# A change to a kernel

A Trainium2 kernel in raw Bass. Each change is traced through the code before it is run; then its result is given, and at the end why.

## The inputs

From the reference program:

~~~python
kernel_name = 'mk_prb_d1_jaxref_r8_91dd50'
~~~

The reference program's inputs, by name, type and shape:

~~~text
L0_attn_u: float32 [8, 512, 128]
L0_attn_W_in: float32 [128, 812]
L0_attn_W_out: float32 [256, 128]
L0_attn_dt_bias: float32 [4]
L0_attn_B_bias: float32 [4, 128]
L0_attn_C_bias: float32 [4, 128]
L0_attn_B_norm_w: float32 [128]
L0_attn_C_norm_w: float32 [128]
L0_attn_D: float32 [4]
L0_ffn_w_router: float32 [8, 128]
L0_ffn_w_up: float32 [8, 512, 128]
L0_ffn_b_up: float32 [8, 512]
L0_ffn_w_down: float32 [8, 128, 512]
L0_ffn_b_down: float32 [8, 128]
~~~

## The kernel

This version passes the check below. Parts that the changes do not touch are left out, as marked.

~~~python
import math
from contextlib import ExitStack
import concourse.bass as bass
from concourse import mybir
ALU = mybir.AluOpType
ACT = mybir.ActivationFunctionType
AX_X = mybir.AxisListType.X
F32 = mybir.dt.float32
F16 = mybir.dt.float16
I32 = mybir.dt.int32
P = 128
B, L, DM = 8, 512, 128
T = B * L // P
TB = L // P
NH, HD = 4, 64
DI = NH * HD
NA = 32
NE = 8
U = 512
UC = U // P
RB = 2 * P
XB = 2 * B * L // RB + NE
XBPAD = XB + 4
XT, XPAD = XB * RB // P, XBPAD * RB // P
BP1 = 4
EPS = 1e-5
A_FLOOR = 1e-4
C_B, C_C, C_UB, C_UC, C_DT, C_A, C_TRAP, C_ANG, C_RT = 0, 128, 256, 260, 264, 268, 272, 276, 308
NP1 = C_RT + NE
NP2 = 2 * DI
TWO_PI_HI = 6.28125
TWO_PI_LO = 2 * math.pi - TWO_PI_HI
NEVER = -1e30
R_DIFF, R_CHOSEN, R_ALL = 12, 13, 35
ROUND = 1.5 * 2.0 ** 23
def build(nc, x, w_in, cols, rows, w_out, w_up, b_up, w_dn, b_dn, out):
    xv = x.rearrange("(b t p) d -> b p t d", t=TB, p=P)
# ... lines 38 to 41 left out
    with ExitStack() as ctx:
# ... lines 43 to 46 left out
        bank = [ctx.enter_context(nc.psum_tensor(f"bank{n}", [P, 512], F32)) for n in range(8)]
        ident = sb("ident", [P, P])
        upper = sb("upper", [P, P])
        ones = sb("ones", [P, P])
# ... lines 51 to 53 left out
        before = sb("before", [P, P])
# ... lines 55 to 74 left out
        nw = rowp[:, 0:2 * P]
# ... lines 76 to 80 left out
        x_all = sb("x_all", [P, T * P])
        xh = sb("xh", [P, (T + 1) * P], F16)
        xl = sb("xl", [P, (T + 1) * P], F16)
        proj = sb("proj", [P, (T + 1) * NP1 + 2 * P])
        cs = sb("cs", [P, (T + 1) * 2 * P])
# ... lines 86 to 89 left out
        bc0 = sb("bc0", [P, T])
        r_bc = sb("r_bc", [P, 2, T + 2])
        r_t = sb("r_t", [P, 2, T + 2])
        TH = T * NH
        dt_all, adt, beta, omega, gg = (sb(n, [P, TH + NH]) for n in ("dt_all", "adt", "beta", "omega", "gg"))
# ... lines 95 to 102 left out
        sidx = sb("sidx", [P, 2, 4], I32)
        junk = sb("junk", [P, 2, P])
        bcn = sb("bcn", [P, 2 * P])
        kq = sb("kq", [P, 2, 2 * NH * P])
        rp = sb("rp", [P, 4, 2 * NH * NA])
# ... lines 108 to 114 stand in the diff
        mm = sb("mm", [P, NH * P])
        zt = sb("zt", [P, DI])
        xs_raw = sb("xs_raw", [P, 2, DI])
        sz = sb("sz", [P, 2, DI])
        xg = sb("xg", [P, 2, DI])
        xw = sb("xw", [P, 2, DI])
# ... lines 121 to 134 stand in the diff
        turned = bank[7][:, 0:RB].bitcast(F16)
        hf = sb("hf", [P, 2, 2 * RB])
        hh = sb("hh", [P, 2, 2, UC, RB], F16)
        yb = kq[:, 1, :].rearrange("p (b n) -> p b n", n=P)
        gb = [hf[:, q, :].rearrange("p (t k n) -> p t k n", t=2, k=2) for q in range(2)]
        hh32 = hh[:, :, :, :, :].rearrange("p a b c n -> p (a b c n)").bitcast(F32)
        stage = [hf[:, :, :].rearrange("p a n -> p (a n)"), hh32[:, 0:1024], hh32[:, 1024:2048], rp[:, :, :].rearrange("p a n -> p (a n)"), kq[:, 1, :]]
        NST = len(stage)
        y1, y2, y3, yg = (sb(n, [P, DI]) for n in ("y1", "y2", "y3", "yg"))
        ygt = sb("ygt", [P, DI])
        S = {n: sem(n) for n in (
# ... lines 146 to 161 stand in the diff
        el_in = [sem(f"el_in{n}") for n in range(TB)]
        block = ctx.enter_context(nc.Block())
        def tok(ap, n):
            return ap.unsqueeze(2).to_broadcast([P, NH, n])
# ... lines 166 to 174 left out
        def _(sp):
            sp.dma_start(wf[:, 0:2 * P], w_in[:, 0:2 * P]).then_inc(S["wf_in"], 16)
            sp.dma_start(wf[:, C_DT:], w_in[:, 2 * P:]).then_inc(S["wf_in"], 16)
            for b in range(B):
                sp.dma_start(x_all[:, b * 512:(b + 1) * 512].rearrange("p (t d) -> p t d", t=TB), xv[b]).then_inc(S["x_in"], 16)
            sp.wait_ge(S["zeros"], 1)
            sp.dma_start(xg_dram.rearrange("(c p r) d -> p c (r d)", p=P, r=4), zeros.unsqueeze(1).to_broadcast([P, XPAD // 4, 8 * P])
                         ).then_inc(S["xg_zeroed"], 16)
            sp.wait_ge(S["pads"], 1)
            sp.dma_start(ell_dram[TH:TH + TB * NH, :], zero4[:, :]).then_inc(S["pad_out"], 16)
            sp.wait_ge(S["ellt_sb"], 1)
            sp.dma_start(ell_dram[0:TH, :], ellt[:, :]).then_inc(S["ell_out"], 16)
            sp.wait_ge(S["ell_out"], 16)
            sp.wait_ge(S["pad_out"], 16)
            ell_t = ell_dram.rearrange("(t h) p -> t (h p)", h=NH)
            for j in range(TB):
                sp.dma_start(el[:, j, :], ell_t[j, :].partition_broadcast(P)).then_inc(el_in[j], 16)
            def prefetch(first, last):
                with sp.Fori(first, last) as i:
                    for j in range(TB):
                        sp.wait_ge(S["e_masked"], i * TB + (j + 1))
                        sp.dma_start(el[:, j, :], ell_t[bass.ds(i * TB + (TB + j), 1), :].rearrange("o n -> (o n)").partition_broadcast(P)
                                     ).then_inc(el_in[j], 16)
            def load_piece(n):
                src = w_up if n < TB else w_dn
                sp.dma_start(stage[n % NST], src[:, (n % TB) * 1024:(n % TB + 1) * 1024]).then_inc(w_raw[n % NST], 16)
            for n in range(3):
                load_piece(n)
            prefetch(0, BP1)
            for n in range(3, 2 * TB):
                if n < NST:
                    sp.wait_ge(S["intra_mm"], BP1 * TB + 1)
                    sp.wait_ge(S["kq_ready"], BP1 * TB + 1)
                else:
                    sp.wait_ge(S["wx_lo"], n - NST + 1)
# ... lines 210 to 212 left out
            sp.wait_ge(S["sent"], BP1 * TB + 2)
            sp.wait_ge(S["wx_lo"], 2 * TB)
            for g in range(2):
                sp.dma_start(xgb[:, 4 * g:4 * g + 4, :], xgv[g]).then_inc(S[f"xg_in{g}"], 16)
            with sp.Fori(0, XT // 8) as i:
                for g in range(2):
                    sp.wait_ge(S["x_t"], i * 4 + (2 * g + 2))
                    sp.dma_start(xgb[:, 4 * g:4 * g + 4, :], xgv[bass.ds(i * 2 + (2 + g), 1)].rearrange("o p t d -> (o p) t d")).then_inc(S[f"xg_in{g}"], 16)
# ... lines 221 to 235 stand in the diff
                             ao_view[:, bass.ds(i * TB, TB), 0:P]).then_inc(S["stored"], 16)
            sp.wait_ge(S["stored"], 16 * B)
        @block.gpsimd
        def _(pool):
            pl = nc.gpsimd
            for name in ("xc_made", "y_out0", "y_out1"):
                pool.sem_inc(S[name], 1)
            for name in ("gelu", "y_copied", "rows_low", "y_a"):
                pool.sem_inc(S[name], 1)
            pool.sem_inc(S["down_mm"], 2)
            pool.sem_inc(S["combine2"], 3)
            pool.sem_inc(S["sent"], 2)
            pl.memset(ident[:, :], 0.0).then_inc(S["const_zero"], 1)
            pl.memset(upper[:, :], 1.0).then_inc(S["const_zero"], 1)
            pl.memset(shift[:, :], 0.0).then_inc(S["const_zero"], 1)
            pl.memset(wrap[:, :], 0.0).then_inc(S["const_zero"], 1)
            pl.memset(ones[:, :], 1.0).then_inc(S["const_zero"], 1)
            pool.wait_ge(S["const_zero"], 5)
            pl.affine_select(out=ident[:, :], in_=ident[:, :], compare_op=ALU.not_equal, fill=1.0, base=0,
# ... lines 255 to 261 left out
            pl.memset(zeros, 0.0).then_inc(S["zeros"], 1)
            pl.affine_select(out=before[:, :], in_=ones[:, :], compare_op=ALU.is_gt, fill=0.0, base=0,
                             pattern=[[1, P]], channel_multiplier=-1).then_inc(S["const_made"], 1)
            pl.iota(tile_row[:, :], pattern=[[1, XBPAD]], base=0, channel_multiplier=0, allow_small_or_imprecise_dtypes=True).then_inc(S["iotas"], 1)
            pl.iota(full_row[:, :], pattern=[[RB, T]], base=0, channel_multiplier=0, allow_small_or_imprecise_dtypes=True).then_inc(S["iotas"], 1)
            pl.iota(first_row[:, :], pattern=[[-1, NE]], base=NE, channel_multiplier=0, allow_small_or_imprecise_dtypes=True).then_inc(S["iotas"], 1)
            pool.wait_ge(S["const_made"], 5)
            pl.tensor_copy(ident16[:, :], ident[:, :]).then_inc(S["ident_low"], 1)
            pl.memset(sel[:, :], 0.0).then_inc(S["bd_made"], 1)
            pl.memset(bds[:, :], 0.0).then_inc(S["bd_made"], 1)
            pool.wait_ge(S["bd_made"], 2)
            for p in (0, 32):
                pl.memset(sel[p:p + 1, :], 1.0).then_inc(S["bd_made"], 1)
                pool.dma_start(bds[p:p + 1, :], b_dn.rearrange("(o n) -> o n", o=1)).then_inc(S["bd_in"], 16)
            pool.wait_ge(S["bd_made"], 4)
            pl.memset(zero4[:, :], 0.0).then_inc(S["pads"], 1)
            pl.memset(xh[:, T * P:], 0.0).then_inc(S["pads"], 1)
            pl.memset(xl[:, T * P:], 0.0).then_inc(S["pads"], 1)
            pl.memset(proj[:, T * NP1:], 0.0).then_inc(S["pads"], 1)
            pl.memset(cs[:, T * 2 * P:], 0.0).then_inc(S["pads"], 1)
            pl.memset(ss[:, :, T:], 0.0).then_inc(S["pads"], 1)
# ... lines 283 to 289 stand in the diff
            def recurrence(first, last, moves):
                with pool.Fori(first, last) as i:
                    for j in range(TB):
                        n = i * TB + j
                        if j in (1, 2):
                            pool.wait_ge(S["st_made"], i * 3 + j + 1)
                            pl.tensor_tensor(heads(std[:, :]), heads(st[:, (j - 1) % 2, :]), tok(cd[:, bass.ds(i * (TB * NH) + j * NH, NH)], HD), ALU.mult
                                             ).then_inc(S["st_decayed"], 1)
                        pool.wait_ge(S["e_exp"], n + 1)
                        pool.wait_ge(el_in[(j + 1) % TB], (i + (1 if j < TB - 1 else 2)) * 16)
                        pool.wait_ge(S["x_copied"], i * TB + (j + 1) + 1)
                        pl.tensor_tensor(heads(xc[:, j % 2, :]), heads(xs_raw[:, j % 2, :]), tok(coef[:, bass.ds(i * (TB * NH) + j * NH, NH)], HD), ALU.mult
                                         ).then_inc(S["xc_made"], 1)
# ... lines 303 to 308 stand in the diff
                    pool.sem_inc(S["sent"], 1)
                if j:
                    arrived(j - 1)
                pool.wait_ge(S["staged"], 2 * (i * TB + (j + 1)))
                pl.tensor_tensor(sx[:, j % 2, :, 1, :], junk[:, :, :], sx[:, j % 2, :, 0, :], ALU.subtract).then_inc(S["rows_low"], 1)
                pool.wait_ge(S["rows_low"], i * TB + (j + 2))
                pool.sem_inc(S["go"], 1)
# ... lines 316 to 321 left out
            def fetch_results(par, n):
                pool.wait_ge(S["idx_made"], n + 1)
                pool.wait_ge(S["combine2"], 2 * n + 1)
                pool.sem_inc(S["go"], 1)
                for t in range(2):
                    for k in range(2):
                        pool.indirect_dma_start(gb[par][:, t, k, :], None, yg_dram,
# ... lines 329 to 334 stand in the diff
                pool.wait_ge(S[f"y_out{g}"], 16 * (XT // 8) + 1)
            pool.wait_ge(S["h_lo"], 2 * (XB + 2))
            fetch_results(0, 0)
# ... lines 338 to 352 stand in the diff
            act.dma_start(bu[:, :], b_up).then_inc(S["bu_in"], 16)
            act.wait_ge(S["cross_mm"], 1)
            sc.copy(wf[:, C_UB:C_DT], bank[0][:, 0:2 * NH]).then_inc(S["cross_copied"], 1)
            sc.copy(kappa[:, :], bank[1][:, 0:NH]).then_inc(S["cross_copied"], 1)
            act.wait_ge(S["ln_chain"], 6)
            sc.activation(ln_t[:, :], ve[:, :], ACT.Sqrt).then_inc(S["ln_sqrt"], 1)
            def high(i, j):
                act.wait_ge(S["xn_t"], i * TB + (j + 1))
                sc.copy(xh[:, bass.ds(i * 512 + j * P, P)], bank[j % 2][:, 0:P]).then_inc(S["xh_made"], 1)
            def project_out(i, j):
                act.wait_ge(S["proj_mm"], i * TB + (j + 1))
                ps = bank[2 + j % 2]
                sc.copy(proj[:, bass.ds(i * (TB * NP1) + j * NP1, NP1)], ps[:, 0:NP1]).then_inc(S["proj_out"], 1)
                act.wait_ge(S["sq_done"], 2 * (i * TB + j) + 1)
                for c in range(2):
                    sc.activation(junk[:, c, :], ps[:, c * P:(c + 1) * P], ACT.Square,
                                  accum_out=ss[:, c, bass.ds(i * TB + j, 1)]).then_inc(S["sq_done"], 1)
            with act.Fori(0, B) as i:
# ... lines 371 to 376 left out
            sc.activation(r_t[:, :, :], ss[:, :, :], ACT.Sqrt).then_inc(S["small_act"], 1)
            act.wait_ge(S["small"], 4)
            sc.activation(e8[:, :, :], q8[:, :, :], ACT.Exp).then_inc(S["small_act"], 1)
            pr = proj[:, 0:T * NP1].rearrange("p (t n) -> p t n", t=T)
            trap = pr[:, :, C_TRAP:C_TRAP + NH]
            sc.activation(beta[:, 0:TH].rearrange("p (t h) -> p t h", h=NH), trap, ACT.Exp, scale=-1.0).then_inc(S["small_act"], 1)
            sc.activation(omega[:, 0:TH].rearrange("p (t h) -> p t h", h=NH), trap, ACT.Exp).then_inc(S["small_act"], 1)
            act.wait_ge(S["ell_mm"], 1)
            sc.copy(ell[:, 0:TH], bank[5][:, 0:TH]).then_inc(S["small_act"], 1)
            sc.activation(expell[:, 0:TH], bank[5][:, 0:TH], ACT.Exp).then_inc(S["small_act"], 1)
            sc.mul(nell[:, 0:TH], bank[5][:, 0:TH], -1.0).then_inc(S["small_act"], 1)
            sc.activation(cd[:, 0:TH], bank[6][:, 0:TH], ACT.Exp).then_inc(S["small_act"], 1)
            act.wait_ge(S["ellt_mm"], 1)
            sc.copy(ellt[:, :], bank[7][:, 0:P]).then_inc(S["ellt_sb"], 1)
            act.wait_ge(S["small"], 25)
            sc.activation(dece[:, :], dece[:, :], ACT.Exp).then_inc(S["small_act"], 1)
# ... lines 393 to 407 stand in the diff
                e.then_inc(S["e_exp"], 1)
            def norms(at, rb, rc):
                sc.activation(bcn[:, 0:P], proj[:, at(C_B)], ACT.Copy, scale=rb)
                sc.activation(bcn[:, P:], proj[:, at(C_C)], ACT.Copy, scale=rc).then_inc(S["b_norm"], 1)
            def zx_out(par, n):
                act.wait_ge(S["zx_mm"], n + 1)
                ps = bank[0]
                sc.activation(zt[:, :], ps[:, 0:DI], ACT.Tanh, scale=0.5).then_inc(S["z_tanh"], 1)
                sc.copy(xs_raw[:, par, :], ps[:, DI:2 * DI]).then_inc(S["x_copied"], 1)
            def kq_out(n):
                act.wait_ge(S["kq_tr"], n + 1)
                sc.copy(kqt[:, 0, :], bank[2][:, :]).then_inc(S["kt_copied"], 1)
                sc.copy(kqt[:, 1, :], bank[3][:, :]).then_inc(S["qt_copied"], 1)
            act.wait_ge(S["small"], 40)
            norms(lambda c: slice(c, c + P), r_bc[:, 0, 0:1], r_bc[:, 1, 0:1])
            act.wait_ge(S["e_masked"], 1)
# ... lines 424 to 429 left out
            def recurrence(first, last, moves):
              with act.Fori(first, last) as i:
                for j in range(TB):
                    t, nxt = i * TB + j, i * TB + (j + 1)
                    if j:
                        act.wait_ge(S["inter_mm"], i * 3 + j)
                        act.wait_ge(S["y_b"], t + 1)
# ... lines 437 to 441 left out
                    act.wait_ge(S["sz_made"], nxt + 1)
                    act.wait_ge(S["xg_made"], t + 1)
                    act.wait_ge(S["xw_made"], t + 1)
# ... lines 445 to 457 left out
            def stage_rows(i, j):
                act.wait_ge(S["sent"], i * TB + (j + 1))
                act.wait_ge(S["rows_low"], i * TB + (j + 1))
                for t in range(2):
                    n = i * 8 + (2 * j + t)
                    sc.activation(junk[:, t, :], x_all[:, bass.ds(n * P, P)], ACT.Identity,
                                  bias=nmr[:, bass.ds(n, 1)], scale=rstd[:, bass.ds(n, 1)]).then_inc(S["rows_made"], 1)
# ... lines 465 to 470 left out
            def stage_places(i, j):
                i = i - BP1
                act.wait_ge(gath[j % 2], i * 128 + (64 * (j // 2) + 64))
                for t in range(2):
                    n = i * 8 + (2 * j + t)
                    sc.activation(x_all[:, bass.ds(n * P, P)], gb[j % 2][:, t, 0, :], ACT.Copy, scale=gate[:, 0, bass.ds(n, 1)]).then_inc(S["combine1"], 1)
                places((j + 1) % 2, i * TB + (j + 1), bass.ds(i * 16 + (j + 1) * 4, 4))
            recurrence(0, BP1, stage_rows)
            act.wait_ge(S["sent"], BP1 * TB + 2)
            for n in range(2 * TB):
                act.wait_ge(w_raw[n % NST], 16 * (n // NST + 1))
                sc.copy(piece(n, 0), by_chunk(stage[n % NST])).then_inc(S["wx_hi"], 1)
            def copy_rows(par, n):
                act.wait_ge(S["x_t"], n + 1)
                sc.copy(xgt[:, par, :, :], turned.rearrange("p (q n) -> p q n", q=2)).then_inc(S["xg_copied"], 1)
            def gelus(par, n, b):
                for half in range(2):
# ... lines 488 to 490 left out
                    for c in range(UC // 2):
                        g = sc.activation(hf[:, half, c * RB:(c + 1) * RB], up_banks[par][half][:, c * RB:(c + 1) * RB], ACT.Gelu,
                                          bias=bu[:, 2 * half + c:][:, bass.ds(b, 1)])
# ... lines 494 to 502 left out
            with act.Fori(0, XB // 8) as i:
                for k in range(8):
                    copy_rows((k + 1) % 2, i * 8 + (k + 3))
                    at = bias_at(bass.ds(i * 8 + (k + 2), 1))
                    act.wait_ge(S["down_mm"], i * 8 + (k + 3))
                    sc.copy(y1[:, :].rearrange("p (t n) -> p t n", t=2), bank[1][:, :].rearrange("p (t q n) -> p t q n", t=2, q=2)[:, :, 1, :]).then_inc(S["y_lo"], 1)
                    gelus(k % 2, i * 8 + (k + 2), at)
            places(0, 0, slice(0, 4))
            recurrence(BP1, B, stage_places)
# ... lines 512 to 519 stand in the diff
            v.tensor_tensor(cross[:, 2 * NH:], bb_t, cb_t, ALU.mult).then_inc(S["cross_made"], 1)
            dve.wait_ge(S["wf_in"], 32)
            dve.wait_ge(S["cross_copied"], 1)
            v.tensor_copy(wh[:, :], wf[:, :]).then_inc(S["w_hi"], 1)
            dve.wait_ge(S["w_hi"], 1)
            v.tensor_tensor(wl[:, :], wf[:, :], wh[:, :], ALU.subtract).then_inc(S["w_lo"], 1)
            dve.wait_ge(S["rows_in"], 16)
# ... lines 527 to 530 left out
            dve.wait_ge(S["x_in"], 16 * B)
            with dve.Fori(0, B) as i:
                for j in range(TB):
                    v.bn_stats(stats[:, bass.ds(i * 24 + j * 6, 6)], x_all[:, bass.ds(i * 512 + j * P, P)]).then_inc(S["stats_done"], 1)
# ... lines 535 to 538 left out
            v.tensor_tensor(nmr[:, :], me, mo, ALU.subtract).then_inc(S["ln_chain"], 1)
# ... lines 540 to 558 left out
            dve.wait_ge(S["ln_chain"], 12)
            def normalise(i, j):
                v.tensor_scalar(xn[:, j, :], x_all[:, bass.ds(i * 512 + j * P, P)], rstd[:, bass.ds(i * TB + j, 1)], nmr[:, bass.ds(i * TB + j, 1)],
                                ALU.mult, ALU.add).then_inc(S["xn_made"], 1)
            def low(i, j):
# ... lines 564 to 591 stand in the diff
                count[0] += 1
                return count[0]
            def after(n):
                dve.wait_ge(S["small"], n)
            dve.wait_ge(S["pads"], 15)
            dve.wait_ge(S["b8"], 2)
            dve.wait_ge(S["sq_done"], 2 * T + 1)
            pr = proj[:, 0:T * NP1].rearrange("p (t n) -> p t n", t=T)
            n = step(v.tensor_scalar(ss[:, :, :], ss[:, :, :], 1.0 / P, EPS, ALU.mult, ALU.add))
            n = step(v.tensor_tensor(v8[:, :, :], pr[:, :, C_DT:C_DT + 2 * NH], bias8[:, :].unsqueeze(1).to_broadcast([P, T, 2 * NH]), ALU.add))
# ... lines 602 to 714 left out
            rstep(v.tensor_tensor(tmp.rearrange("p t e -> p (t e)").rearrange("p (e t) -> p e t", e=NE), ut[:, :, T - 1:T].to_broadcast([P, NE, T]),
                                  full_row[:, :].unsqueeze(1).to_broadcast([P, NE, T]), ALU.is_gt))
            rstep(v.tensor_reduce(rt_tiles[:, :], tmp.rearrange("p t e -> p (t e)").rearrange("p (e t) -> p e t", e=NE), AX_X, ALU.add))
            rstep(v.tensor_tensor_scan(rt_end[:, :], ones[:, 0:NE], rt_tiles[:, :], 0.0, ALU.mult, ALU.add))
            rstep(v.tensor_tensor(rt_start[:, :], rt_end[:, :], rt_tiles[:, :], ALU.subtract))
            te_ = rp[:, :, :].rearrange("p a n -> p (a n)")[:, 0:XBPAD * NE].rearrange("p (s e) -> p s e", e=NE)
            rstep(v.tensor_tensor(te_, tile_row[:, :].unsqueeze(2).to_broadcast([P, XBPAD, NE]), rt_end[:, :].unsqueeze(1).to_broadcast([P, XBPAD, NE]), ALU.is_ge))
            ts_ = rp[:, :, :].rearrange("p a n -> p (a n)")[:, XBPAD * NE:XBPAD * (NE + 1)]
            rstep(v.tensor_reduce(ts_, te_, AX_X, ALU.add))
            rstep(v.tensor_scalar(tile_expert[:, :], ts_, NE - 1.0, float(U), ALU.min, ALU.mult))
            rstep(v.tensor_scalar(tile_bias[:, :], ts_, NE - 1.0, float(UC), ALU.min, ALU.mult))
            rstep(v.tensor_tensor(cnt[:, :], upto[:, :], cnt[:, :], ALU.subtract))
            rstep(v.scalar_tensor_tensor(out=et, in0=rt_start[:, :].unsqueeze(2).to_broadcast([P, NE, T]), scalar=float(RB), in1=et, op0=ALU.mult, op1=ALU.add))
            rstep(v.tensor_tensor(lg2, bank[2][:, 0:T * NE].rearrange("p (t e) -> p t e", e=NE), cnt[:, :].rearrange("p (e t) -> p t e", e=NE), ALU.add))
            for k, oh in enumerate((oh1, oh2)):
# ... lines 730 to 757 stand in the diff
                k4 = kq[:, par, :].rearrange("p (q h n) -> p q h n", q=2, h=NH)
                b4 = kq_bias.rearrange("p (q h n) -> p q h n", q=2, h=NH)
                for q in range(2):
                    s = v.tensor_tensor(k4[:, q], bcn[:, q * P:(q + 1) * P].unsqueeze(1).to_broadcast([P, NH, P]), b4[:, q], ALU.add)
                    s.then_inc(S["kq_biased"], 1)
                dve.wait_ge(S["kq_biased"], 2 * n + 2)
                x1, x2 = k4[:, :, :, 0:NA], k4[:, :, :, NA:2 * NA]
                r = [rp[:, k, :].rearrange("p (q h n) -> p q h n", q=2, h=NH) for k in range(4)]
                c, s = (cv[:, k, :].rearrange("p (h n) -> p h n", h=NH).unsqueeze(1).to_broadcast([P, 2, NH, NA]) for k in range(2))
# ... lines 767 to 771 left out
                v.tensor_tensor(x1, r[0], r[1], ALU.subtract).then_inc(S["kq_first"], 1)
                v.tensor_tensor(x2, r[2], r[3], ALU.add).then_inc(S["kq_ready"], 1)
            dve.wait_ge(S["cos_made"], B + 1)
            rope(slice(0, 2 * P), 0, 0)
            def recurrence(first, last, extra):
              with dve.Fori(first, last) as i:
                for j in range(TB):
# ... lines 779 to 782 left out
                    dve.wait_ge(S["x_copied"], nxt + 1)
                    v.scalar_tensor_tensor(out=sz[:, par, :], in0=zt[:, :], scalar=1.0, in1=bank[0][:, 0:DI], op0=ALU.add, op1=ALU.mult).then_inc(S["sz_made"], 1)
                    xr = heads(xs_raw[:, par, :])
                    v.tensor_tensor(heads(xg[:, par, :]), xr, tok(gg[:, hs], HD), ALU.mult).then_inc(S["xg_made"], 1)
                    v.tensor_tensor(heads(xw[:, par, :]), xr, tok(ge[:, hs], HD), ALU.mult).then_inc(S["xw_made"], 1)
                    dve.wait_ge(S["w_mm"], i * 3 + min(j, 3) + 1)
                    rope(bass.ds((i * (TB * 2 * P) + (j + 1) * 2 * P), 2 * P), 1 - par, nxt)
                    dve.wait_ge(S["s_mm"], nxt)
                    dve.wait_ge(S["e_exp"], nxt + 1)
                    dve.wait_ge(S["intra_mm"], t + 1)
                    v.tensor_tensor(mm[:, :], bank[4][:, :], em[:, par, :], ALU.mult).then_inc(S["m_made"], 1)
                    if j < 3:
                        dve.wait_ge(S["w_mm"], i * 3 + (j + 1) + 1)
                        if j == 0:
                            v.tensor_copy(st[:, 0, :], bank[6][:, 0:DI]).then_inc(S["st_made"], 1)
                        else:
                            dve.wait_ge(S["st_decayed"], i * 2 + j)
                            v.tensor_tensor(st[:, j % 2, :], std[:, :], bank[6][:, 0:DI], ALU.add).then_inc(S["st_made"], 1)
# ... lines 801 to 803 left out
                        v.tensor_tensor(y2[:, :], bank[5][:, 0:DI], xc[:, par, :], ALU.add).then_inc(S["y_b"], 1)
# ... lines 805 to 808 left out
                        v.tensor_tensor(y2[:, :], y1[:, :], y3[:, :], ALU.add).then_inc(S["y_b"], 1)
# ... lines 810 to 813 left out
            def combine(i, j):
                i = i - BP1
                dve.wait_ge(gath[j % 2], i * 128 + (64 * (j // 2) + 64))
                for t in range(2):
                    at = bass.ds(i * (8 * P) + (2 * j + t) * P, P)
                    dve.wait_ge(S["combine1"], i * 8 + (2 * j + t + 1))
                    v.scalar_tensor_tensor(out=x_all[:, at], in0=gb[j % 2][:, t, 1, :], scalar=gate[:, 1, bass.ds(i * 8 + (2 * j + t), 1)], in1=x_all[:, at],
                                           op0=ALU.mult, op1=ALU.add).then_inc(S["combine2"], 1)
            recurrence(0, BP1, lambda i, j: None)
            dve.wait_ge(S["bd_in"], 32)
            dve.wait_ge(S["intra_mm"], BP1 * TB + 1)
            dve.wait_ge(S["sent"], BP1 * TB + 2)
# ... lines 826 to 829 left out
            v.tensor_tensor(bd[32:33, :], bds[32:33, :], bd[32:33, :], ALU.subtract).then_inc(S["bd_made"], 1)
            for n in range(2 * TB):
                dve.wait_ge(S["wx_hi"], n + 1)
                v.tensor_tensor(piece(n, 1), by_chunk(stage[n % NST]), piece(n, 0), ALU.subtract).then_inc(S["wx_lo"], 1)
            def split_hidden(par, n):
                if not isinstance(n, int):
                    dve.wait_ge(S["down_mm"], n + 1)
                for half in range(2):
# ... lines 838 to 842 left out
                    v.tensor_tensor(l, f, h, ALU.subtract).then_inc(S["h_lo"], 1)
            def results(k, n):
                dve.wait_ge(S["y_lo"], n + 1)
                v.tensor_tensor(yb[:, 2 * k:2 * k + 2, :], y1[:, :].rearrange("p (t n) -> p t n", t=2),
                                bank[1][:, :].rearrange("p (t q n) -> p t q n", t=2, q=2)[:, :, 0, :], ALU.add).then_inc(S["y_copied"], 1)
            split_hidden(0, 0)
            split_hidden(1, 1)
            with dve.Fori(0, XB // 8) as i:
                for k in range(8):
                    if k % 2 == 0:
                        dve.wait_ge(S[f"y_out{k // 2 % 2}"], i * 32 + (k // 4) * 16 + 1)
                    results(k % 4, i * 8 + k)
                    split_hidden(k % 2, i * 8 + (k + 2))
# ... lines 856 to 871 stand in the diff
            te.matmul(bank[0][:, NH:2 * NH], wct, cross[:, NH:2 * NH], start=True, stop=True)
            te.matmul(bank[1][:, 0:NH], ones[:, :], cross[:, 2 * NH:], start=True, stop=True).then_inc(S["cross_mm"], 1)
            pe.wait_ge(S["w_lo"], 1)
            pe.wait_ge(S["cross_copied"], 2)
            def three(ps, at, cols):
                te.matmul(ps, xh[:, at], wh[:, cols], start=True, stop=False)
                te.matmul(ps, xh[:, at], wl[:, cols], start=False, stop=False)
                return te.matmul(ps, xl[:, at], wh[:, cols], start=False, stop=True)
            def turn(i, j):
                pe.wait_ge(S["xn_made"], i * TB + (j + 1))
                if j >= 2:
                    pe.wait_ge(S["xl_made"], i * TB + (j - 1) + 1)
                else:
                    pe.wait_ge(S["xl_made"], i * TB + 1)
                te.transpose(bank[j % 2][:, 0:P], xn[:, j, :], ident[:, :]).then_inc(S["xn_t"], 1)
            def project(i, j):
                pe.wait_ge(S["xl_made"], i * TB + (j + 1) + 1)
                pe.wait_ge(S["sq_done"], 2 * (i * TB + max(j - 1, 0)) + 1)
                three(bank[2 + j % 2][:, 0:NP1], bass.ds(i * 512 + j * P, P), slice(0, NP1)).then_inc(S["proj_mm"], 1)
            with pe.Fori(0, B) as i:
# ... lines 892 to 897 left out
            te.matmul(bank[5][:, 0:TH], upper[:, :], adt[:, 0:TH], start=True, stop=True)
            te.matmul(bank[6][:, 0:TH], ones[:, :], adt[:, 0:TH], start=True, stop=True).then_inc(S["ell_mm"], 1)
            te.matmul(bank[4][:, 0:TH], shift[:, :], omega[:, 0:TH], start=True, stop=False)
            te.matmul(bank[4][:, 0:TH], wrap[:, :], omega[:, NH:TH + NH], start=False, stop=True).then_inc(S["ell_mm"], 1)
            pe.wait_ge(S["small_act"], 5)
            te.transpose(bank[7][:, 0:P], ell[:, 0:TH], ident[:, :]).then_inc(S["ellt_mm"], 1)
            pe.wait_ge(S["route"], R_CHOSEN)
# ... lines 905 to 917 stand in the diff
                pe.wait_ge(S["kq_ready"], n + 1)
                pe.wait_ge(S["kq_first"], n + 1)
                pe.wait_ge(S["qt_copied"], n)
                for q in range(2):
                    for h in range(NH):
                        m = te.transpose(bank[2 + q][:, h * P:(h + 1) * P], kq[:, par, (q * NH + h) * P:(q * NH + h + 1) * P], ident[:, :])
                m.then_inc(S["kq_tr"], 1)
            def scores(n):
                pe.wait_ge(S["kt_copied"], n + 1)
                pe.wait_ge(S["qt_copied"], n + 1)
                pe.wait_ge(S["m_made"], n + 1)
# ... lines 929 to 935 stand in the diff
            scores(0)
            def recurrence(first, last):
              with pe.Fori(first, last) as i:
                for j in range(TB):
                    par = j % 2
                    t, nxt = i * TB + j, i * TB + (j + 1)
                    pe.wait_ge(S["st_made"], i * 3 + j + 1)
                    if j:
                        pe.wait_ge(S["y_a"], i * 3 + j)
                        for h in range(NH):
                            c = slice(h * HD, (h + 1) * HD)
                            m = te.matmul(bank[1][:, c], kqt[:, 1, h * P:(h + 1) * P], st[:, (j - 1) % 2, c], start=True, stop=True)
                        m.then_inc(S["inter_mm"], 1)
                    if j < 3:
                        pe.wait_ge(S["xw_made"], nxt + 1)
                        for h in range(NH):
                            c = slice(h * HD, (h + 1) * HD)
                            m = te.matmul(bank[6][:, c], kq[:, par, h * P:(h + 1) * P], xw[:, par, c], start=True, stop=True)
                        m.then_inc(S["w_mm"], 1)
                    pe.wait_ge(S["x_copied"], nxt + 1)
                    pe.wait_ge(S["sz_made"], nxt + 1)
                    zx(bass.ds(i * 512 + (j + 1) * P, P))
                    pe.wait_ge(S["m_made"], nxt + 1)
                    pe.wait_ge(S["xg_made"], nxt + 1)
                    pe.wait_ge(S["y_b"], t + 1)
# ... lines 961 to 963 left out
                    m.then_inc(S["intra_mm"], 1)
                    turn_kq(1 - par, nxt)
                    pe.wait_ge(S["y_gated"], nxt)
                    pe.wait_ge(S["out_copied"], t + 1)
                    for c in range(2):
                        m = te.transpose(bank[7][:, c * P:(c + 1) * P], yg[:, c * P:(c + 1) * P], ident[:, :])
                    m.then_inc(S["yt_mm"], 1)
# ... lines 971 to 977 left out
            def turn_rows(k, n, load):
# ... lines 979 to 982 left out
                for q in range(2):
                    for t in range(2):
                        at = (q * 2 + t) * P
# ... lines 986 to 1031 left out
def kernel(L0_attn_u, L0_attn_W_in, L0_attn_W_out, L0_attn_dt_bias, L0_attn_B_bias, L0_attn_C_bias,
# ... lines 1033 to 1040 left out
    bw, cw = np.asarray(L0_attn_B_norm_w), np.asarray(L0_attn_C_norm_w)
# ... lines 1042 to 1059 left out
~~~

## The check

Each version is built for the chip and then run in the instruction-level simulator with its race detector on. The run must end, and the outputs must be finite and agree with the reference within bounds. A version can fail by a data race, a semaphore race, a deadlock, NaN or inf, wrong values, a read of memory that it has not written, or a refusal by the build. The simulator fills memory that was never written with NaN and refuses most reads of bytes that still belong to an earlier tile. The race detector takes semaphore waits and drains, with what follows from them, as order. Queue order serves between TensorE's matmuls and transposes, except in the row-tile case below; on another engine it does not order a compute instruction's write after an earlier compute instruction's read, whatever the distance. It also counts as data races, when nothing orders them, two engines on one PSUM bank and 32-partition quadrant, reads included; two matmuls from different row tiles of one tiling mode into one bank and quadrant; and two Pool instructions in which different Q7 cores both read or both write the same 16 partitions, the cores being counted from each operand's start partition. A wait on an engine's compute instruction covers its earlier compute instructions. Most reads of SBUF or PSUM bytes last written under another tensor's name are refused, padding included.

## Change 1, to the kernel above

~~~diff
--- before.py
+++ after.py
@@ -108,7 +108,7 @@
         kqt = sb("kqt", [P, 2, NH * P])
         el = sb("el", [P, TB, NH * P])
         ee = sb("ee", [P, 2, NH * P])
-        ang, th, tk, ta = (kq[:, k // 2, (k % 2) * 512:(k % 2 + 1) * 512] for k in range(4))
+        ang, th = (tuple(kq[:, k, q * 512:(q + 1) * 512] for q in range(2)) for k in range(2))
         xn, bw = (ee[:, k, :].rearrange("p (t n) -> p t n", t=TB) for k in range(2))
         v8, e8, s8, q8 = (el[:, k, 0:T * 2 * NH].rearrange("p (t n) -> p t n", t=T) for k in range(4))
         p8 = el[:, 0, 256:512].rearrange("p (t n) -> p t n", t=T)
@@ -121,14 +121,15 @@
         xc = sb("xc", [P, 2, DI])
         st = sb("st", [P, 2, DI])
         std = sb("std", [P, DI])
+        tk, ta = (a[:, :, :].rearrange("p a n -> p (a n)") for a in (xg, xw))
         zeros = cs[:, 0:4 * P].bitcast(F16)
-        xback = [a.rearrange("p (t d) -> p t d", t=TB) for a in (kq[:, 0, 0:512], kq[:, 0, 512:1024], kq[:, 1, 0:512], kq[:, 1, 512:1024],
-                                                                 el[:, 0, :], el[:, 1, :], el[:, 2, :], el[:, 3, :])]
         x16, p16 = x_all[:, :].bitcast(F16), proj[:, :].bitcast(F16)
         NU = NE * U
         wu_h, wu_l = x16[:, 0:NU], x16[:, NU:2 * NU]
         wd = p16[:, 0:2 * NU].rearrange("p (m q n) -> p m q n", q=2, n=P)
         bd = p16[:, 2 * NU:2 * NU + NE * P]
+        x_in2 = proj[:, 0:T * P]
+        assert T * P <= BP1 * TB * NP1
         assert (2 * NU + NE * P) * 2 <= BP1 * TB * NP1 * 4 and 4 * NU <= T * P * 4
         xgb = rp[:, :, :].rearrange("p a n -> p (a n)").bitcast(F16).rearrange("p (b n) -> p b n", n=2 * P)
         xgt = sx[:, :, :, :, :].rearrange("p a q t n -> p a q (t n)")
@@ -146,16 +147,16 @@
             "x_in", "wf_in", "cols_in", "rows_in", "wo_in", "const_zero", "const_made", "pads",
             "cross_made", "kappa_in", "cross_mm", "cross_copied", "w_hi", "w_lo", "wo_half", "b8",
             "stats_done", "ln_chain", "ln_sqrt", "xn_made", "xn_t", "xh_made", "xl_made",
-            "proj_mm", "proj_out", "sq_done", "bc_weighted", "bc0_done",
+            "proj_mm", "proj_out", "sq_done", "bc_weighted", "bw_made", "bc0_done",
             "small", "small_act", "om_shift", "ell_mm", "ellt_mm", "ellt_sb", "ell_out", "pad_out",
-            "r_sqrt", "ang_made", "theta_mm", "red1", "red2", "red3", "red4", "sin_made", "abs_made", "cos_made",
+            "r_sqrt", "ang_made", "theta_mm", "red1", "red2", "red3", "red4", "red5", "sin_made", "abs_made", "cos_made",
             "zx_mm", "z_tanh", "x_copied", "sz_made", "xg_made", "xw_made", "xc_made",
             "b_norm", "kq_biased", "rotated", "kq_first", "kq_ready",
             "kq_tr", "kt_copied", "qt_copied", "s_mm", "e_exp", "e_masked", "m_made",
             "inter_mm", "w_mm", "intra_mm", "st_decayed", "st_made", "y_a", "y_b", "y_c", "y_gated",
             "yt_mm", "yt_copied", "out_mm", "out_copied", "out_sum", "stored", "iotas", "route", "rt_mask", "rt_mm", "rt_exp", "xg_zeroed", "zeros", "staged", "xg_in0", "xg_in1",
             "wx_hi", "wx_lo", "bd_in", "bd_made", "bu_in", "x_t", "xg_copied", "up_mm", "gelu", "h_hi", "h_lo",
-            "down_mm", "y_lo", "y_copied", "y_out0", "y_out1", "idx_made", "combine1", "combine2", "x_again", "moe_sum", "sent", "rows_made", "go", "rows_low", "ident_low")}
+            "down_mm", "y_lo", "y_copied", "y_out0", "y_out1", "idx_made", "combine1", "combine2", "x_again", "x_added", "sent", "rows_made", "go", "rows_low", "ident_low")}
         scat = [sem(f"scat{n}") for n in range(2)]
         gath = [sem(f"gath{n}") for n in range(2)]
         w_raw = [sem(f"w_raw{n}") for n in range(NST)]
@@ -221,15 +222,10 @@
                 for g in range(2):
                     sp.wait_ge(S["y_copied"], i * 4 + (2 * g + 2 + 1))
                     sp.dma_start(ygv[bass.ds(i * 2 + g, 1)].rearrange("o p t d -> (o p) t d"), yb[:, 4 * g:4 * g + 4, :]).then_inc(S[f"y_out{g}"], 16)
+            sp.wait_ge(S["down_mm"], XB + 2)
+            for b in range(B):
+                sp.dma_start(x_in2[:, b * 512:(b + 1) * 512].rearrange("p (t d) -> p t d", t=TB), xv[b]).then_inc(S["x_again"], 16)
             prefetch(BP1, B)
-            for b in range(B):
-                if b == 0:
-                    sp.wait_ge(S["out_copied"], T + 1)
-                    sp.wait_ge(S["s_mm"], T + 1)
-                    sp.wait_ge(S["e_masked"], T + 1)
-                    for j in range(TB):
-                        sp.wait_ge(el_in[j], 16 * (B + 1))
-                sp.dma_start(xback[b], xv[b]).then_inc(S["x_again"], 16)
             with sp.Fori(0, B) as i:
                 sp.wait_ge(S["out_sum"], i + 1)
                 sp.dma_start(ov[bass.ds(i, 1)].rearrange("o p t d -> (o p) t d"),
@@ -283,7 +279,25 @@
             pl.memset(slot[:, T:, :], 0.0).then_inc(S["pads"], 1)
             for a in (dt_all, omega, gg, expell, ge, coef, cd, nell):
                 pl.memset(a[:, TH:], 0.0).then_inc(S["pads"], 1)
+            pool.wait_ge(S["rows_in"], 16)
+            with pool.Fori(0, B) as i:
+                pv = proj[:, bass.ds(i * (TB * NP1), TB * NP1)].rearrange("p (t n) -> p t n", t=TB)
+                pool.wait_ge(S["proj_out"], i * TB + TB)
+                pl.tensor_tensor(pv[:, :, 0:2 * P], pv[:, :, 0:2 * P], nw.unsqueeze(1).to_broadcast([P, TB, 2 * P]), ALU.mult).then_inc(S["bc_weighted"], 1)
+                pool.wait_ge(S["bc_weighted"], i + 1)
+                pool.wait_ge(S["bc0_done"], i + 1)
+                pl.tensor_tensor(bw[:, :, :], pv[:, :, C_B:C_B + P], pv[:, :, C_C:C_C + P], ALU.mult).then_inc(S["bw_made"], 1)
             pool.wait_ge(S["small"], 40)
+            with pool.Fori(0, B // 2) as i:
+                for par in range(2):
+                    n = i * 2 + par
+                    pool.wait_ge(S["theta_mm"], n + 1)
+                    pv = proj[:, bass.ds(n * (TB * NP1), TB * NP1)].rearrange("p (t n) -> p t n", t=TB)
+                    for t in range(TB):
+                        a = pl.tensor_tensor(ang[par][:, t * P:(t + 1) * P].rearrange("p (h n) -> p h n", h=NH),
+                                             pv[:, t, C_ANG:C_ANG + NA].unsqueeze(1).to_broadcast([P, NH, NA]),
+                                             tok(dt_all[:, bass.ds(n * (TB * NH) + t * NH, NH)], NA), ALU.mult)
+                    a.then_inc(S["ang_made"], 1)
             pool.wait_ge(el_in[0], 16)
             pl.affine_select(out=heads(ee[:, 0, :]), in_=heads(el[:, 0, :]), compare_op=ALU.is_gt,
                              fill=NEVER, base=0, pattern=[[0, NH], [1, P]], channel_multiplier=-1).then_inc(S["e_masked"], 1)
@@ -303,6 +317,8 @@
                         pl.affine_select(out=heads(ee[:, (j + 1) % 2, :]), in_=heads(el[:, (j + 1) % TB, :]), compare_op=ALU.is_gt,
                                          fill=NEVER, base=0, pattern=[[0, NH], [1, P]], channel_multiplier=-1).then_inc(S["e_masked"], 1)
                         moves(i, j)
+                        if first == BP1:
+                            add_input(i, j)
             def send(i, j):
                 def arrived(k):
                     pool.wait_ge(scat[k % 2], i * 128 + 64 * (k // 2 + 1))
@@ -329,6 +345,11 @@
                                                 bass.IndirectOffsetOnAxis(ap=sidx[:, par, 2 * t + k:2 * t + k + 1], axis=0)).then_inc(gath[par], 16)
             def fetch(i, j):
                 fetch_results((j + 1) % 2, (i - BP1) * TB + (j + 1))
+            def add_input(i, j):
+                n = (i - BP1) * TB + j
+                pool.wait_ge(S["x_again"], (i - BP1) * 16 + 16)
+                at = cs[:, bass.ds(n * (2 * P), P)]
+                pl.tensor_tensor(at, at, x_in2[:, bass.ds(n * P, P)], ALU.add).then_inc(S["x_added"], 1)
             pool.wait_ge(S["xg_zeroed"], 16)
             recurrence(0, BP1, send)
             for g in range(2):
@@ -338,15 +359,17 @@
             recurrence(BP1, B, fetch)
             pool.wait_ge(gath[0], 16 * 4 * (BP1 * TB // 2 + 1))
             pool.wait_ge(S["x_again"], 16 * B)
-            for b in range(B):
+            pool.wait_ge(S["out_copied"], T + 1)
+            for b in range(BP1, B):
                 at = ao_view[:, b * TB:(b + 1) * TB, 0:P]
-                pool.wait_ge(S["moe_sum"], b + 1)
-                pl.tensor_tensor(at, at, xback[b], ALU.add).then_inc(S["out_sum"], 1)
+                pl.tensor_tensor(at, at, x_in2[:, b * 512:(b + 1) * 512].rearrange("p (t d) -> p t d", t=TB), ALU.add).then_inc(S["x_added"], 1)
         @block.scalar
         def _(act):
             sc = nc.scalar
-            for name in ("sq_done", "cos_made", "sin_made", "abs_made", "e_exp", "out_copied", "x_copied"):
+            for name in ("sq_done", "cos_made", "e_exp", "out_copied", "x_copied"):
                 act.sem_inc(S[name], 1)
+            act.sem_inc(S["sin_made"], 2)
+            act.sem_inc(S["abs_made"], 2)
             act.dma_start(colp[:, :], cols).then_inc(S["cols_in"], 16)
             act.dma_start(rowp[:, :], rows.partition_broadcast(P)).then_inc(S["rows_in"], 16)
             act.dma_start(wo[:, :, :], w_out.rearrange("(c p) d -> p c d", p=P)).then_inc(S["wo_in"], 16)
@@ -393,15 +416,16 @@
             act.wait_ge(S["route"], R_DIFF)
             sc.activation(rt_m2[:, :], rt_m2[:, :], ACT.Exp).then_inc(S["rt_exp"], 1)
             act.wait_ge(S["xg_zeroed"], 16)
-            with act.Fori(0, B) as i:
-                act.wait_ge(S["red4"], i + 1 + 1)
-                cv = cs[:, bass.ds(i * (TB * 2 * P), TB * 2 * P)].rearrange("p (t c n) -> p t c n", t=TB, c=2)
-                tv = th[:, :].rearrange("p (t n) -> p t n", t=TB)
-                sc.activation(cv[:, :, 1, :], tv, ACT.Sin).then_inc(S["sin_made"], 1)
-                act.wait_ge(S["cos_made"], i + 1)
-                sc.activation(ta[:, :], th[:, :], ACT.Abs).then_inc(S["abs_made"], 1)
-                act.wait_ge(S["abs_made"], i + 1 + 1)
-                sc.activation(cv[:, :, 0, :], ta[:, :].rearrange("p (t n) -> p t n", t=TB), ACT.Sin, bias=math.pi / 2, scale=-1.0).then_inc(S["cos_made"], 1)
+            with act.Fori(0, B // 2) as i:
+                for par in range(2):
+                    n = i * 2 + par
+                    act.wait_ge(S["red5"], n + 1)
+                    cv = cs[:, bass.ds(n * (TB * 2 * P), TB * 2 * P)].rearrange("p (t c n) -> p t c n", t=TB, c=2)
+                    sc.activation(cv[:, :, 1, :], th[par].rearrange("p (t n) -> p t n", t=TB), ACT.Sin).then_inc(S["sin_made"], 1)
+                    act.wait_ge(S["cos_made"], n + 1)
+                    sc.activation(ta[:, :], th[par], ACT.Abs).then_inc(S["abs_made"], 1)
+                    act.wait_ge(S["abs_made"], n + 3)
+                    sc.activation(cv[:, :, 0, :], ta[:, :].rearrange("p (t n) -> p t n", t=TB), ACT.Sin, bias=math.pi / 2, scale=-1.0).then_inc(S["cos_made"], 1)
             def exps(par, col):
                 for h in range(NH):
                     e = sc.activation(em[:, par, h * P:(h + 1) * P], ee[:, par, h * P:(h + 1) * P], ACT.Exp, bias=nell[:, col(h)])
@@ -512,8 +536,9 @@
         @block.vector
         def _(dve):
             v = nc.vector
-            for name in ("bc0_done", "red4", "m_made", "y_b", "st_made", "sz_made", "xg_made", "xw_made", "xl_made"):
+            for name in ("bc0_done", "m_made", "y_b", "st_made", "sz_made", "xg_made", "xw_made", "xl_made"):
                 dve.sem_inc(S[name], 1)
+            dve.sem_inc(S["red3"], 2)
             dve.wait_ge(S["cols_in"], 16)
             v.tensor_scalar(cross[:, 0:NH], cb_t, wn_b, None, ALU.mult).then_inc(S["cross_made"], 1)
             v.tensor_scalar(cross[:, NH:2 * NH], bb_t, wn_c, None, ALU.mult).then_inc(S["cross_made"], 1)
@@ -564,28 +589,23 @@
                 dve.wait_ge(S["xh_made"], i * TB + (j + 1))
                 at = bass.ds(i * 512 + j * P, P)
                 v.tensor_tensor(xl[:, at], bank[j % 2][:, 0:P], xh[:, at], ALU.subtract).then_inc(S["xl_made"], 1)
-            def weigh(i):
-                dve.wait_ge(S["proj_out"], i * TB + TB)
-                pv = proj[:, bass.ds(i * (TB * NP1), TB * NP1)].rearrange("p (t n) -> p t n", t=TB)
-                v.tensor_tensor(pv[:, :, 0:2 * P], pv[:, :, 0:2 * P], nw.unsqueeze(1).to_broadcast([P, TB, 2 * P]), ALU.mult).then_inc(S["bc_weighted"], 1)
-                dve.wait_ge(S["bc_weighted"], i + 1)
-                dve.wait_ge(S["bc0_done"], i * TB + 1)
+            def products(i):
+                dve.wait_ge(S["bw_made"], i + 1)
+                v.tensor_reduce(bc0[:, bass.ds(i * TB, TB)], bw[:, :, :], AX_X, ALU.add).then_inc(S["bc0_done"], 1)
+            def sequence(i):
                 for j in range(TB):
-                    at = i * (TB * NP1) + j * NP1
-                    v.scalar_tensor_tensor(out=bw[:, j, :], in0=proj[:, bass.ds(at + C_B, P)], scalar=1.0, in1=proj[:, bass.ds(at + C_C, P)],
-                                           op0=ALU.mult, op1=ALU.mult, accum_out=bc0[:, bass.ds(i * TB + j, 1)]).then_inc(S["bc0_done"], 1)
+                    low(i, j)
+                    if not isinstance(i, int) or i == 0 or j < TB - 2:
+                        normalise(i + (j + 2) // TB, (j + 2) % TB)
+                    if j == 1 and not (isinstance(i, int) and i == 0):
+                        products(i - 1)
             normalise(0, 0)
             normalise(0, 1)
-            with dve.Fori(0, B - 1) as i:
-                for j in range(TB):
-                    low(i, j)
-                    normalise(i + (j + 2) // TB, (j + 2) % TB)
-                weigh(i)
-            for j in range(TB):
-                low(B - 1, j)
-                if j < TB - 2:
-                    normalise(B - 1, j + 2)
-            weigh(B - 1)
+            sequence(0)
+            with dve.Fori(1, B - 1) as i:
+                sequence(i)
+            sequence(B - 1)
+            products(B - 1)
             count = [0]
             def step(ins):
                 ins.then_inc(S["small"], 1)
@@ -730,28 +750,21 @@
                 rstep(v.tensor_tensor(tmp, oh, lg2, ALU.mult))
                 rstep(v.tensor_reduce(slot[:, 0:T, k], tmp, AX_X, ALU.add))
             assert rcount[0] == R_ALL, rcount
-            def angle_steps(i, par):
-                pv = proj[:, bass.ds(i * (TB * NP1), TB * NP1)].rearrange("p (t n) -> p t n", t=TB)
-                for t in range(TB):
-                    a = v.tensor_tensor(ang[:, t * P:(t + 1) * P].rearrange("p (h n) -> p h n", h=NH),
-                                        pv[:, t, C_ANG:C_ANG + NA].unsqueeze(1).to_broadcast([P, NH, NA]),
-                                        tok(dt_all[:, bass.ds(i * (TB * NH) + t * NH, NH)], NA), ALU.mult)
-                a.then_inc(S["ang_made"], 1)
-            with dve.Fori(0, B) as i:
-                dve.wait_ge(S["theta_mm"], i + 1)
-                angle_steps(i, 0)
-                dve.wait_ge(S["theta_mm"], i + 1 + 1)
-                v.tensor_scalar(tk[:, :], bank[0][:, :], 1.0 / (2 * math.pi), ROUND, ALU.mult, ALU.add).then_inc(S["red1"], 1)
-                dve.wait_ge(S["red1"], i + 1)
-                v.tensor_scalar(tk[:, :], tk[:, :], ROUND, None, ALU.subtract).then_inc(S["red2"], 1)
-                dve.wait_ge(S["red2"], i + 1)
-                dve.wait_ge(S["sin_made"], i + 1)
-                dve.wait_ge(S["abs_made"], i + 1)
-                v.scalar_tensor_tensor(out=th[:, :], in0=tk[:, :], scalar=-TWO_PI_HI, in1=bank[0][:, :], op0=ALU.mult, op1=ALU.add).then_inc(S["red3"], 1)
-                dve.wait_ge(S["red3"], 2 * i + 1)
-                v.scalar_tensor_tensor(out=th[:, :], in0=tk[:, :], scalar=-TWO_PI_LO, in1=th[:, :], op0=ALU.mult, op1=ALU.add).then_inc(S["red3"], 1)
-                dve.wait_ge(S["red3"], 2 * i + 2)
-                v.tensor_scalar(th[:, :], th[:, :], math.pi, -math.pi, ALU.min, ALU.max).then_inc(S["red4"], 1)
+            with dve.Fori(0, B // 2) as i:
+                for par in range(2):
+                    n = i * 2 + par
+                    dve.wait_ge(S["theta_mm"], n + 3)
+                    v.tensor_scalar(tk[:, :], bank[par][:, :], 1.0 / (2 * math.pi), ROUND, ALU.mult, ALU.add).then_inc(S["red1"], 1)
+                    dve.wait_ge(S["red1"], n + 1)
+                    v.tensor_scalar(tk[:, :], tk[:, :], ROUND, None, ALU.subtract).then_inc(S["red2"], 1)
+                    dve.wait_ge(S["red2"], n + 1)
+                    dve.wait_ge(S["sin_made"], n + 1)
+                    dve.wait_ge(S["abs_made"], n + 1)
+                    v.scalar_tensor_tensor(out=th[par], in0=tk[:, :], scalar=-TWO_PI_HI, in1=bank[par][:, :], op0=ALU.mult, op1=ALU.add).then_inc(S["red3"], 1)
+                    dve.wait_ge(S["red3"], n + 3)
+                    v.scalar_tensor_tensor(out=th[par], in0=tk[:, :], scalar=-TWO_PI_LO, in1=th[par], op0=ALU.mult, op1=ALU.add).then_inc(S["red4"], 1)
+                    dve.wait_ge(S["red4"], n + 1)
+                    v.tensor_scalar(th[par], th[par], math.pi, -math.pi, ALU.min, ALU.max).then_inc(S["red5"], 1)
             def rope(ct, par, n):
                 cv = cs[:, ct].rearrange("p (c n) -> p c n", c=2)
                 dve.wait_ge(S["b_norm"], n + 1)
@@ -856,16 +869,17 @@
             for g in range(2):
                 dve.wait_ge(S[f"y_out{g}"], 16 * (XT // 8) + 1)
             recurrence(BP1, B, combine)
+            dve.wait_ge(S["combine2"], T + 3)
             for b in range(B):
                 at = ao_view[:, b * TB:(b + 1) * TB, 0:P]
-                dve.wait_ge(S["out_copied"], T + 1)
-                dve.wait_ge(S["combine2"], T + 3)
-                v.tensor_tensor(at, at, x_all[:, b * 512:(b + 1) * 512].rearrange("p (t n) -> p t n", t=TB), ALU.add).then_inc(S["moe_sum"], 1)
+                dve.wait_ge(S["x_added"], BP1 * TB + max(b - BP1 + 1, 0))
+                v.tensor_tensor(at, at, x_all[:, b * 512:(b + 1) * 512].rearrange("p (t n) -> p t n", t=TB), ALU.add).then_inc(S["out_sum"], 1)
         @block.tensor
         def _(pe):
             te = nc.tensor
-            for name in ("theta_mm", "intra_mm", "w_mm", "yt_mm"):
+            for name in ("intra_mm", "w_mm", "yt_mm"):
                 pe.sem_inc(S[name], 1)
+            pe.sem_inc(S["theta_mm"], 2)
             pe.wait_ge(S["cross_made"], 3)
             pe.wait_ge(S["const_made"], 5)
             te.matmul(bank[0][:, 0:NH], wbt, cross[:, 0:NH], start=True, stop=True)
@@ -905,13 +919,15 @@
             pe.wait_ge(S["const_made"], 5)
             te.matmul(bank[2][:, 0:T * NE], before[:, :], mm[:, 0:T * NE], start=True, stop=True).then_inc(S["rt_mm"], 1)
             te.matmul(bank[3][:, 0:T * NE], ones[:, :], mm[:, 0:T * NE], start=True, stop=True).then_inc(S["rt_mm"], 1)
-            with pe.Fori(0, B) as i:
-                pe.wait_ge(S["ang_made"], i + 1)
-                pe.wait_ge(S["red4"], i + 1)
-                te.matmul(bank[0][:, :], upper[:, :], ang[:, :], start=True, stop=False)
-                for k in range(1, TB):
-                    m = te.matmul(bank[0][:, k * P:], ones[:, :], ang[:, 0:(TB - k) * P], start=False, stop=(k == TB - 1))
-                m.then_inc(S["theta_mm"], 1)
+            with pe.Fori(0, B // 2) as i:
+                for par in range(2):
+                    n = i * 2 + par
+                    pe.wait_ge(S["ang_made"], n + 1)
+                    pe.wait_ge(S["red3"], n + 1)
+                    te.matmul(bank[par][:, :], upper[:, :], ang[par], start=True, stop=False)
+                    for k in range(1, TB):
+                        m = te.matmul(bank[par][:, k * P:], ones[:, :], ang[par][:, 0:(TB - k) * P], start=False, stop=(k == TB - 1))
+                    m.then_inc(S["theta_mm"], 1)
             def zx(at):
                 three(bank[0][:, :], at, slice(NP1, NP1 + NP2)).then_inc(S["zx_mm"], 1)
             def turn_kq(par, n):
@@ -929,7 +945,7 @@
                 for h in range(NH):
                     m = te.matmul(bank[4][:, h * P:(h + 1) * P], kqt[:, 0, h * P:(h + 1) * P], kqt[:, 1, h * P:(h + 1) * P], start=True, stop=True)
                 m.then_inc(S["s_mm"], 1)
-            pe.wait_ge(S["red4"], B + 1)
+            pe.wait_ge(S["red5"], B)
             pe.wait_ge(S["proj_out"], T)
             zx(slice(0, P))
             turn_kq(0, 0)
~~~

### Trace

1. Hunks in diff order.
 - `ang`, `th` become pairs of halves of `kq[:,0]` and `kq[:,1]`.
 - `tk`, `ta` move onto `xg`, `xw`. `xback` goes. `x_in2 = proj[:, 0:T*P]` is new.
 - Semaphores: `bw_made`, `red5`, `x_added` added; `moe_sum` removed.
 - SP: eight reloads of x into `x_in2`, before `prefetch(BP1, B)`, all on `x_again`.
 - Pool: weighting and `bw` products; angle products; `add_input` inside the second recurrence; final adds for b=4..7.
 - ACT: Sin/Abs/Cos loop over two parities; `sin_made`, `abs_made` start at 2.
 - DVE: `products`/`sequence` replace `weigh`; the reduction uses `bank[par]`; `red3` starts at 2; the final sum waits on `x_added`.
 - PE: theta alternates banks 0 and 1; `theta_mm` starts at 2; then `red5 >= B`.

2. Weighting on Pool. Can `bw` be overwritten before its reduction? `bc0_done` starts at 1 and Pool waits for `i + 1`. Trip 0 needs 1; trip 1 needs 2, so `products(0)` has ended; trip 7 needs 8, so `products(6)` has. DVE waits `bw_made >= i + 1` before reading. The in-place product on `pv` is closed by `pool.wait_ge(S["bc_weighted"], i + 1)`. Both Pool operands start at partition 0, so each core keeps to its own 16 partitions. All operands are SBUF, which Pool needs.

3. DVE sequence. `sequence(0)` normalises (0,2), (0,3), (1,0), (1,1). The loop i=1..6 ends with (7,0), (7,1); `sequence(7)` does only (7,2), (7,3). Products 0..6 run at j=1 and 7 at the end, eight in all. Is there a cycle? `products(i-1)` needs `proj_out` 4i. The old `weigh(i-1)` wanted the same count earlier in the DVE stream, so the new wait asks no more. `bc0_done` now ends at 9; any reader of it in omitted lines is not visible, and the printed waits before the small steps do not use it.

4. Angle loop, semaphores.
 - Pool writes `ang[par]` after `theta_mm >= n + 1`: for n=0,1 the initial 2 suffices; n=2 needs 3, matmul 0 done; n=7 needs 8, matmul 5 done, same half.
 - PE writes `bank[par]` after `red3 >= n + 1`: n=2 needs 3, so the last bank read of trip 0 is over.
 - DVE waits `theta_mm >= n + 3`, which is matmul n.
 - `th[par]` is rewritten at n=2 after `sin_made >= 3` and `abs_made >= 3`, both ACT readers of trip 0.
 - `tk` is reused after the waits on `red3` and `red4`.
 - `ta` is rewritten after `cos_made >= n + 1`, which with the start of 1 means trip n-1 has read it.
 These counts hold through n=7.

5. Handover of those buffers. DVE writes `kq`, `xg`, `xw` only after `cos_made >= B + 1`, which covers ACT's use of `th` and `ta`; `ang` is covered through theta and the reductions. `tk` and `ta` remain views of `xg` and `xw`, so the tensor names agree. PE's `red5 >= B` precedes `zx` on bank 0. Earlier uses of bank 1 end before Pool passes `small >= 40`, hence before `ang_made`. Pool may now write `kq[:,0]` while DVE still routes; where every routing temporary lives is in omitted lines.

6. `x_in2` space. It takes floats 0..4095 of `proj`; the first 16 tiles hold 16*316 = 5056. The second recurrence uses tiles from 16 on. `wd` and `bd` lie there too. XB = 8192/256 + 8 = 40, and `down_mm` starts at 2, so `down_mm >= 42` is after all 40 down products. The overwrite is ordered.

7. Completion of the reload. SP issues
 `for b in range(B): sp.dma_start(x_in2[:, b*512:...], xv[b]).then_inc(S["x_again"], 16)`
 with no wait between, so eight transfers may be in flight on one semaphore. Pool then does
 `pool.wait_ge(S["x_again"], (i - BP1) * 16 + 16)`,
 with thresholds 16, 32, 48, 64 at i=4..7.
 Does 16 mean that transfer 0 has landed? The Trainium skill, on DMA, states that each participating engine posts its own +1, that completion is not FIFO per issuing engine, and that two DMAs in flight sharing one semaphore can satisfy the count for the earlier before it has fully landed. So 16 can be, for example, 15 from transfer 0 and one from transfer 1.
 The old code waited only for the whole `16 * B`, which no mixture can fake.

8. Does another wait of Pool close it? Before `add_input` at i=4, j=0, Pool waits for `e_exp`, `el_in[1]`, `x_copied`, plus `idx_made` and `combine2` in `fetch`. `el_in` belongs to prefetch transfers issued after the reload. The others come from compute that never reads `x_in2`. SP does not wait on `x_again`. Likely nothing closes it for n=0..2. The read `x_in2[:, bass.ds(n * P, P)]` for n=0..2 therefore rests on a wait that increments of eight unordered transfers can meet.
 The other per-stream DMA waits differ: `el_in[j]` has one transfer outstanding, `xg_in0` and `xg_in1` are split, and `x_in` is awaited in full.

9. Remaining places. `add_input` updates `cs` tiles 0..15 during t=16..31; Pool's wait `e_exp >= n + 1` at those t covers the earlier ACT work on tiles 16 back. The final Pool adds wait for `x_again >= 128` and `out_copied >= T + 1`. DVE waits `x_added` 16 for b<=3, then 17..20; Pool makes 16 + 4 = 20. No cycle: Pool's first `add_input` needs only transfers that SP issues before its second prefetch.

10. Weighing. The double-buffered reduction and the Pool products have closed counts; omitted routing aliases and a hidden `bc0_done` reader stay small risks. The one printed fault is the partial wait on `x_again`, present on every schedule because the eight reloads are issued together. The detector should meet it as a wait satisfiable by different increments, a semaphore race; it could instead be named as a data race on `proj`. The forecast is C.

Verdict before the run: it fails with a semaphore race (chance of passing: 10 in 100).

### Result

The version failed with a semaphore race.

~~~text
SemaphoreRace: Pool (I-6273) waits for semaphore $211 x_again >= 16, which can be met by SP (I-190) (incremented it to 16) and also by SP (I-197) (incremented it to 128): on hardware the wait may pass after either.
~~~

## Trying a fix

Step 7 found this. `I-6273` is the first `add_input` wait; `I-190` and `I-197`, at 16 and 128, are the first and eighth reloads on `x_again`. The wait must count all eight, as the final one does; this leaves SP's issue unchanged. Other printed DMA waits show no such slip.

~~~diff
--- before.py
+++ after.py
@@ -348,5 +348,5 @@
             def add_input(i, j):
                 n = (i - BP1) * TB + j
-                pool.wait_ge(S["x_again"], (i - BP1) * 16 + 16)
+                pool.wait_ge(S["x_again"], 16 * B)
                 at = cs[:, bass.ds(n * (2 * P), P)]
                 pl.tensor_tensor(at, at, x_in2[:, bass.ds(n * P, P)], ALU.add).then_inc(S["x_added"], 1)
~~~

All eight reloads add 128, so `x_again >= 16 * B` needs every increment and leaves none uncounted. Pool may wait longer at its first `add_input`, but SP issues all reloads before `prefetch(BP1, B)`, after `down_mm >= 42`, which does not depend on this recurrence; no cycle arises. A hidden data race remains possible, chiefly Pool's early writes of `ang` in `kq` beside routing temporaries in left-out lines. Passing is likely. Chance of passing: 84 in 100.

The patched version passed the check.

The run confirms that waiting for the full count ends the race, and it reports no second fault, so the doubt over routing temporaries in left-out lines, a guess, found no support; the version was not run on a chip. The patch cures the fault. It gives up adding the early slices while later reloads are in flight; a semaphore per reload, awaited at 16, could keep that, untested.

## Why change 1 failed

The deciding rule is in the Trainium skill's DMA page: with several DMAs in flight on one semaphore, a partial count can be filled by the +1s of later ones. The earlier kernel also put eight reloads on `x_again`, but was protected by waiting only for `16 * B`.

A chip could be harmed too: Pool could add old `proj` bytes from a slice that has not fully landed. The skill page reports such stale reads on trn2 in one test program; this kernel on a chip is not run.

The trace in hindsight. Steps 7 and 8 decided it: eight transfers on one count, thresholds 16 to 64, and, for n=0..2, no other Pool wait that covers the landing. One remark in step 8 is false, though its conclusion stands for n=0..2: at i=4, j=0 Pool asks `el_in[1]` for (4 + 1) * 16 = 80, which the one initial transfer and the four of `prefetch(0, BP1)` supply, all issued before the reload and not after it, so that wait could not cover the reload at all. The result settles step 10's doubt over the name: the detector reports the wait, not a data race on `proj`. The patched version keeps the double-buffered angle loop and the Pool products unchanged, so steps 2 to 5 missed no fault that the check finds; this includes step 3's unseen `bc0_done` reader and step 5's unseen routing aliases, both of which rested on left-out lines.

To carry over. When a wait for a whole batch of DMAs on one semaphore is changed to per-transfer thresholds, check that every transfer the threshold does not count is ordered after the wait, or after the completion of the transfers it counts. If one is not, the full total, or a semaphore for each transfer in flight, shows that the data has landed.
